# PSUM placement of the token-tile transposes in the expert stage of a fused LRU, MoE and gating kernel

A Trainium2 kernel in raw Bass, reviewed for correctness before it was run.

## The reference

~~~python
import numpy as np
import jax
import jax.numpy as jnp
def _softmax(x, axis=-1):
    return jax.nn.softmax(x, axis=axis)
def _gelu(x):
    return jax.nn.gelu(x, approximate=True)
def _silu(x):
    return jax.nn.silu(x)
def _sigmoid(x):
    return jax.nn.sigmoid(x)
def _layernorm(x, axis=-1, eps=1e-05):
    m = jnp.mean(x, axis=axis, keepdims=True)
    v = jnp.var(x, axis=axis, keepdims=True)
    return (x - m) / jnp.sqrt(v + eps)
def _scatter_add(tgt, idx, src, axis=0):
    return tgt.at[idx].add(src)
def _segment_sum(src, seg, n):
    return jax.ops.segment_sum(src, seg, n)
kernel_name = 'mk_recurrent_d1_jaxref_r8_36e326'
def setup_inputs(seed: int=0):
    np.random.seed(seed)
    _w = jnp.asarray
    def _L0_attn_setup():
        import jax, jax.numpy as jnp
        import numpy as np
        B, T, D_IN, D = (16, 256, 128, 128)
        LN_EPS = 1e-05
        def _lru_forward(x, W_in, b_in, params_log, W_mid, b_mid, w1_w, w1_b, w2_w, w2_b, ln_g, ln_b):
            u = jnp.einsum('btd,edh->ebth', x, W_in) + b_in[:, None, None, :]
            in_r, in_i, o = (u[0], u[1], u[2])
            p = jnp.exp(params_log)
            nu, theta, gamma = (p[0], p[1], p[2])
            lam = jnp.exp(jax.lax.complex(-nu, theta))
            uc = jax.lax.complex(gamma * in_r, gamma * in_i)
            f = jnp.broadcast_to(lam, uc.shape)
            def combine(a, b):
                fa, ua = a
                fb, ub = b
                return (fa * fb, fb * ua + ub)
            _, h = jax.lax.associative_scan(combine, (f, uc), axis=1)
            hidden = jnp.concatenate([h[:, -1, :].real, h[:, -1, :].imag], axis=-1)[None]
            hri = jnp.stack([h.real, h.imag])
            out2 = jnp.einsum('ebtd,edh->ebth', hri, W_mid) + b_mid[:, None, None, :]
            out = out2[0] - out2[1] + o
            y = jax.nn.gelu(out @ w1_w + w1_b, approximate=False)
            y = y @ w2_w + w2_b + out
            mean = jnp.mean(y, axis=-1, keepdims=True)
            var = jnp.var(y, axis=-1, keepdims=True)
            y = (y - mean) * jax.lax.rsqrt(var + LN_EPS) * ln_g + ln_b
            return (y, hidden)
        def _reference_tuple_inner(x, W_in, b_in, params_log, W_mid, b_mid, w1_w, w1_b, w2_w, w2_b, ln_g, ln_b):
            return _lru_forward(x, W_in, b_in, params_log, W_mid, b_mid, w1_w, w1_b, w2_w, w2_b, ln_g, ln_b)
        key = jax.random.key(seed)
        ks = jax.random.split(key, 13)
        s_in = 1.0 / np.sqrt(D_IN)
        s_d = 1.0 / np.sqrt(D)
        x = jax.random.normal(ks[0], (B, T, D_IN), jnp.float32)
        W_in = jax.random.uniform(ks[1], (3, D_IN, D), jnp.float32, -s_in, s_in)
        b_in = jax.random.uniform(ks[2], (3, D), jnp.float32, -s_in, s_in)
        r_min, r_max = (0.9, 0.999)
        u1 = jax.random.uniform(ks[3], (D,), jnp.float32)
        u2 = jax.random.uniform(ks[4], (D,), jnp.float32)
        nu_log = jnp.log(-0.5 * jnp.log(u1 * (r_max ** 2 - r_min ** 2) + r_min ** 2))
        theta_log = jnp.log(u2 * 2.0 * np.pi)
        lam_abs = jnp.exp(-jnp.exp(nu_log))
        gamma_log = jnp.log(jnp.sqrt(1.0 - lam_abs ** 2))
        params_log = jnp.stack([nu_log, theta_log, gamma_log])
        W_mid = jax.random.uniform(ks[5], (2, D, D), jnp.float32, -s_d, s_d)
        b_mid = jax.random.uniform(ks[6], (2, D), jnp.float32, -s_d, s_d)
        w1_w = jax.random.uniform(ks[7], (D, D), jnp.float32, -s_d, s_d)
        w1_b = jax.random.uniform(ks[8], (D,), jnp.float32, -s_d, s_d)
        w2_w = jax.random.uniform(ks[9], (D, D), jnp.float32, -s_d, s_d)
        w2_b = jax.random.uniform(ks[10], (D,), jnp.float32, -s_d, s_d)
        ln_g = jnp.ones((D,), jnp.float32)
        ln_b = jnp.zeros((D,), jnp.float32)
        return {'x': x, 'W_in': W_in, 'b_in': b_in, 'params_log': params_log, 'W_mid': W_mid, 'b_mid': b_mid, 'w1_w': w1_w, 'w1_b': w1_b, 'w2_w': w2_w, 'w2_b': w2_b, 'ln_g': ln_g, 'ln_b': ln_b}
    _L0_attn_in = _L0_attn_setup()
    def _L0_ffn_setup():
        import jax, jax.numpy as jnp
        import numpy as np
        D = 128
        H = 512
        E = 8
        B, N = (2, 256)
        key = jax.random.key(seed)
        ks = jax.random.split(key, 5)
        x = jax.random.normal(ks[0], (B, N, D), dtype=jnp.float32)
        W1 = jax.random.normal(ks[1], (E, D, H), dtype=jnp.float32) / np.sqrt(D)
        W2 = jax.random.normal(ks[2], (E, H, D), dtype=jnp.float32) / np.sqrt(H)
        Wg = jax.random.normal(ks[3], (D, E), dtype=jnp.float32) / np.sqrt(D)
        bg = jax.random.normal(ks[4], (E,), dtype=jnp.float32) * 0.01
        return {'x': x, 'W1': W1, 'W2': W2, 'Wg': Wg, 'bg': bg}
    _L0_ffn_in = _L0_ffn_setup()
    _d = {'L0_attn_x': _L0_attn_in['x'], 'L0_attn_W_in': _L0_attn_in['W_in'], 'L0_attn_b_in': _L0_attn_in['b_in'], 'L0_attn_params_log': _L0_attn_in['params_log'], 'L0_attn_W_mid': _L0_attn_in['W_mid'], 'L0_attn_b_mid': _L0_attn_in['b_mid'], 'L0_attn_w1_w': _L0_attn_in['w1_w'], 'L0_attn_w1_b': _L0_attn_in['w1_b'], 'L0_attn_w2_w': _L0_attn_in['w2_w'], 'L0_attn_w2_b': _L0_attn_in['w2_b'], 'L0_attn_ln_g': _L0_attn_in['ln_g'], 'L0_attn_ln_b': _L0_attn_in['ln_b'], 'L0_ffn_W1': _L0_ffn_in['W1'], 'L0_ffn_W2': _L0_ffn_in['W2'], 'L0_ffn_Wg': _L0_ffn_in['Wg'], 'L0_ffn_bg': _L0_ffn_in['bg']}
    _x0 = _d['L0_attn_x']
    _d['L0_attn_x'] = jax.random.normal(jax.random.fold_in(jax.random.key(seed), 1), (16, 256, 128), dtype=_x0.dtype)
    del _x0
    return _d
def reference(L0_attn_x, L0_attn_W_in, L0_attn_b_in, L0_attn_params_log, L0_attn_W_mid, L0_attn_b_mid, L0_attn_w1_w, L0_attn_w1_b, L0_attn_w2_w, L0_attn_w2_b, L0_attn_ln_g, L0_attn_ln_b, L0_ffn_W1, L0_ffn_W2, L0_ffn_Wg, L0_ffn_bg):
    def _L0_attn_ref(x, W_in, b_in, params_log, W_mid, b_mid, w1_w, w1_b, w2_w, w2_b, ln_g, ln_b):
        import jax, jax.numpy as jnp
        import numpy as np
        B, T, D_IN, D = (16, 256, 128, 128)
        LN_EPS = 1e-05
        def _lru_forward(x, W_in, b_in, params_log, W_mid, b_mid, w1_w, w1_b, w2_w, w2_b, ln_g, ln_b):
            u = jnp.einsum('btd,edh->ebth', x, W_in) + b_in[:, None, None, :]
            in_r, in_i, o = (u[0], u[1], u[2])
            p = jnp.exp(params_log)
            nu, theta, gamma = (p[0], p[1], p[2])
            lam = jnp.exp(jax.lax.complex(-nu, theta))
            uc = jax.lax.complex(gamma * in_r, gamma * in_i)
            f = jnp.broadcast_to(lam, uc.shape)
            def combine(a, b):
                fa, ua = a
                fb, ub = b
                return (fa * fb, fb * ua + ub)
            _, h = jax.lax.associative_scan(combine, (f, uc), axis=1)
            hidden = jnp.concatenate([h[:, -1, :].real, h[:, -1, :].imag], axis=-1)[None]
            hri = jnp.stack([h.real, h.imag])
            out2 = jnp.einsum('ebtd,edh->ebth', hri, W_mid) + b_mid[:, None, None, :]
            out = out2[0] - out2[1] + o
            y = jax.nn.gelu(out @ w1_w + w1_b, approximate=False)
            y = y @ w2_w + w2_b + out
            mean = jnp.mean(y, axis=-1, keepdims=True)
            var = jnp.var(y, axis=-1, keepdims=True)
            y = (y - mean) * jax.lax.rsqrt(var + LN_EPS) * ln_g + ln_b
            return (y, hidden)
        def _reference_tuple_inner(x, W_in, b_in, params_log, W_mid, b_mid, w1_w, w1_b, w2_w, w2_b, ln_g, ln_b):
            return _lru_forward(x, W_in, b_in, params_log, W_mid, b_mid, w1_w, w1_b, w2_w, w2_b, ln_g, ln_b)
        return _reference_tuple_inner(x, W_in, b_in, params_log, W_mid, b_mid, w1_w, w1_b, w2_w, w2_b, ln_g, ln_b)[0]
    def _L0_ffn_ref(x, W1, W2, Wg, bg):
        import jax, jax.numpy as jnp
        import numpy as np
        D = 128
        H = 512
        E = 8
        B, N = (2, 256)
        b, n, d = x.shape
        e = Wg.shape[1]
        xf = x.reshape(b * n, d)
        logits = xf @ Wg + bg
        one_hot = jax.nn.one_hot(jnp.argmax(logits, axis=-1), e, dtype=x.dtype)
        h = jax.nn.gelu(jnp.einsum('td,edh->eth', xf, W1), approximate=True)
        y = jnp.einsum('eth,ehd->etd', h, W2)
        out = jnp.einsum('etd,te->td', y, one_hot)
        return out.reshape(b, n, d)
    x = L0_attn_x
    xn = _layernorm(x, axis=-1)
    s = _L0_attn_ref(xn, L0_attn_W_in, L0_attn_b_in, L0_attn_params_log, L0_attn_W_mid, L0_attn_b_mid, L0_attn_w1_w, L0_attn_w1_b, L0_attn_w2_w, L0_attn_w2_b, L0_attn_ln_g, L0_attn_ln_b)
    g = _silu(_L0_ffn_ref(xn, L0_ffn_W1, L0_ffn_W2, L0_ffn_Wg, L0_ffn_bg))
    x = x + s * g
    return x
_drawn_inputs = setup_inputs
def setup_inputs(seed=0):
    import zlib
    import numpy as np
    out = dict(_drawn_inputs(seed))
    spreads = {'L0_attn_ln_g': (1.0, 0.2), 'L0_attn_ln_b': (0.0, 0.1)}
    factors = {'L0_attn_w1_b': 6.279}
    for name, (base, spread) in spreads.items():
        noise = np.random.default_rng([zlib.crc32(name.encode()), seed]).standard_normal(out[name].shape)
        drawn = base * np.exp(spread * noise) if base else spread * noise
        out[name] = jnp.asarray(drawn.astype(out[name].dtype))
    for name, factor in factors.items():
        out[name] = (out[name] * factor).astype(out[name].dtype)
    return out
~~~

## The kernel before

This version failed with a data race:

~~~text
PsumBankConflict: PSUM bank conflict (core 0): DVE READ(bank0) and the earlier PE WRITE(bank0) both use PSUM bank 0, partitions 0-31, and nothing orders them: the earlier instruction is PE instruction #186 and engine DVE is only synchronized with PE instructions through #185. Two engines may not access one 2048-byte PSUM bank within the same 32-partition quadrant at the same time, reads included and whether or not their bytes overlap (here partitions 0-127 on PE and 0-127 on DVE): the bank is one single-ported RAM per partition and the hardware does not arbitrate. On trn2 the NEFF runs to completion and NRT reports TRAINIUM_NC_ERROR_TYPE_PSUM_COLLISION (NRT_EXEC_COMPLETED_WITH_ERR, code 1004), a colliding read can return corrupted data and a colliding Activation or DVE write is mostly dropped; measured for every pairing of a PE write, an Activation read or write and a DVE read or write in one block, clean across quadrants and across banks. Order the two with a semaphore wait, or put them on different banks. (neuron-cc's scheduler fences such pairs, in a pass concourse does not run; Tile serializes the accesses to each PSUM bank.)
Prior Instruction I-1668 :  PE Matmult wait:S[xs_ld1]>=16 out=[dt.float32@bank0_set+128:[[512, 128], [1, 128]]] in=[dt.float32@ident_set:[[128, 128], [1, 128]], dt.float32@xs_in_set+132:[[528, 128], [1, 128]]] start_tensor_calc=True stop_tensor_calc=True is_transpose=True tile_size=(128, 128) tile_position=(0, 0)  update:S[xsT_done]++1
[cut]
~~~

~~~python
from contextlib import ExitStack
import concourse.bass as bass
from concourse import mybir
P = 128
F32 = mybir.dt.float32
BF16 = mybir.dt.bfloat16
I32 = mybir.dt.int32
ALU = mybir.AluOpType
ACT = mybir.ActivationFunctionType
AX_X = mybir.AxisListType.X
CH = 4
EPS = 1e-5
TWO_PI_HI = 6.28125
TWO_PI_LO = 6.283185307179586 - TWO_PI_HI
def lru_moe(nc, x, W_small, columns, rows, W1, W2, Wg, bg, out):
    B, T, D = x.shape
    _, E, H = W1.shape
    NB = B * T // (P * CH)
    NT = NB * CH
    K = T // CH
    HALF = NB // 2
    BPH = B // 2
    HC = H // P
    NTILE = NT + E - 1
    NTOK = B * T
    RW = D + 4
    RING = 4
    NBLK = 2 * CH
    HEAD = 6
    ROUNDS = (NTILE - 1 - HEAD) // RING
    assert D == P and K * 2 == P and H == 512 and E == 8
    xs_dram = nc.dram_tensor("sorted_rows", (NTILE * P, RW), F32, kind="Internal").ap()
    gate_dram = nc.dram_tensor("gate_rows", (NTOK + RING * P, D), F32, kind="Internal").ap()
    ctx = ExitStack()
    with ctx:
        def sb(name, shape, dt=F32):
            return ctx.enter_context(nc.sbuf_tensor(name, shape, dt))
        def sem(name):
            return ctx.enter_context(nc.semaphore(name))
        bank = [ctx.enter_context(nc.psum_tensor(f"bank{i}", [P, 512], F32)) for i in range(8)]
        x_sb = sb("x_sb", [P, NB, CH, D])
        xn = sb("xn", [P, NT, RW])
        xnT = sb("xnT", [P, CH, NB * P])
        w_small = sb("w_small", [P, 7, D])
        wi, wm, w1s, w2s = w_small[:, 0:3, :], w_small[:, 3:5, :], w_small[:, 5, :], w_small[:, 6, :]
        wg = sb("wg", [P, E])
        up_w = sb("up_w", [P, E * H])
        down_w = sb("down_w", [P, E * HC * D])
        cols_sb = sb("cols_sb", [P, 10])
        plog, bin_c, bmid_c = cols_sb[:, 0:3], cols_sb[:, 3:6], cols_sb[:, 6:8]
        w1b_c, w2b_c = cols_sb[:, 8:9], cols_sb[:, 9:10]
        g_row = sb("g_row", [P, D])
        b_row = sb("b_row", [P, D])
        bg_row = sb("bg_row", [P, E])
        ident = sb("ident", [P, P])
        tri = sb("tri", [P, P], BF16)
        ones_b = sb("ones_b", [P, P], BF16)
        ones_f = sb("ones_f", [P, E * (NT + 1)])
        neg_half = sb("neg_half", [P, NT])
        e_minus = sb("e_minus", [P, E])
        tile_at = sb("tile_at", [P, NTILE])
        fill = sb("fill", [P, RING, RW])
        pexp = sb("pexp", [P, 3])
        mag = sb("mag", [P, 2])
        ang = sb("ang", [P, 8])
        angi = sb("angi", [P, 1], I32)
        cs = sb("cs", [P, 2])
        lam = sb("lam", [P, CH + 1, 2])
        glam = sb("glam", [P, CH + 1, 3])
        phas = sb("phas", [P, 16, 2])
        tmp1 = sb("tmp1", [P, 16])
        vbias = sb("vbias", [P, 2])
        cosk = sb("cosk", [P, K])
        sink = sb("sink", [P, K])
        decay = sb("decay", [P, 512])
        wT = sb("wT", [P, 2, D])
        tv = sb("tv", [P, CH - 1, 2, D])
        v_w = sb("v_w", [P, CH, 2, D])
        b_w = sb("b_w", [P, CH + 1, D])
        c_w = sb("c_w", [P, CH + 1, D])
        m_w = sb("m_w", [P, CH, D])
        wtmp = sb("wtmp", [P, 2, 5 * D])
        bm = sb("bm", [P, 1])
        obias = sb("obias", [P, CH])
        st = sb("st", [P, NT, 6])
        mv = sb("mv", [P, NT, 2])
        veps = sb("veps", [P, NT])
        rstd = sb("rstd", [P, NT])
        lg = sb("lg", [P, NT, E])
        cand = sb("cand", [P, NT, E])
        top = sb("top", [P, NT])
        pick = sb("pick", [P, NT])
        onehot = sb("onehot", [P, E, NT], BF16)
        totals = sb("totals", [P, E, NT])
        cnt = sb("cnt", [P, E])
        cnti = sb("cnti", [P, E], I32)
        aug = sb("aug", [P, E, NT + 1])
        base = sb("base", [P, E, NT + 1])
        posm = sb("posm", [P, E, NT])
        slot_f = sb("slot_f", [P, NT])
        slot = sb("slot", [P, NT], I32)
        tcmp = sb("tcmp", [P, NTILE, E - 1])
        tex_f = sb("tex_f", [P, NTILE])
        tex = sb("tex", [P, NTILE], I32)
        ra = sb("ra", [P, 512])
        rb = sb("rb", [P, 512])
        rc = sb("rc", [P, 512])
        rd = sb("rd", [P, 512])
        gs = sb("gs", [P, 2, 512])
        carry = sb("carry", [P, 2, NB * P])
        outT = sb("outT", [P, 4, 512])
        g1 = sb("g1", [P, 2, 512])
        yT = sb("yT", [P, 2, 512])
        fst = sb("fst", [P, NT, 6])
        fmv = sb("fmv", [P, NT, 2])
        fveps = sb("fveps", [P, NT])
        frstd = sb("frstd", [P, NT])
        s_sb = sb("s_sb", [P, NB, CH, D])
        xs_in = sb("xs_in", [P, RING, RW])
        xsT = sb("xsT", [P, 2, P])
        hid = sb("hid", [P, 2, H])
        hidT = sb("hidT", [P, 2, H])
        th = sb("th", [P, 2, D])
        gate = sb("gate", [P, RING, D])
        token = sb("token", [P, NTILE], I32)
        gate_in = sb("gate_in", [P, NB, CH, D])
        x_in = [sem(f"x_in{i}") for i in range(NB)]
        par_in = sem("par_in")
        win_in = sem("win_in")
        wmid_in = sem("wmid_in")
        row_in = sem("row_in")
        up_in = sem("up_in")
        down_in = sem("down_in")
        const_ready = sem("const_ready")
        pool_step = sem("pool_step")
        dve_step = sem("dve_step")
        act_step = sem("act_step")
        fill_ready = sem("fill_ready")
        filled = sem("filled")
        exp_ready = sem("exp_ready")
        ang_ready = sem("ang_ready")
        cs_ready = sem("cs_ready")
        wT_done = sem("wT_done")
        wT_ready = sem("wT_ready")
        tv_ready = sem("tv_ready")
        vT_done = sem("vT_done")
        v_ready = sem("v_ready")
        bc_ready = sem("bc_ready")
        m_done = sem("m_done")
        m_ready = sem("m_ready")
        stat_ready = sem("stat_ready")
        rstd_ready = sem("rstd_ready")
        xn_ready = sem("xn_ready")
        xT_done = sem("xT_done")
        xT_ready = sem("xT_ready")
        logits_done = sem("logits_done")
        onehot_ready = sem("onehot_ready")
        count_done = sem("count_done")
        slot_ready = sem("slot_ready")
        tex_ready = sem("tex_ready")
        vin_done = sem("vin_done")
        carry_ready = sem("carry_ready")
        o_done = sem("o_done")
        outT_ready = sem("outT_ready")
        w1_done = sem("w1_done")
        g1_ready = sem("g1_ready")
        w2_done = sem("w2_done")
        y_ready = sem("y_ready")
        yT_done = sem("yT_done")
        fstat_ready = sem("fstat_ready")
        frstd_ready = sem("frstd_ready")
        z_ready = sem("z_ready")
        s_ready = sem("s_ready")
        sorted_out = sem("sorted_out")
        xs_ld = [sem(f"xs_ld{i}") for i in range(RING)]
        xsT_done = sem("xsT_done")
        xsT_ready = sem("xsT_ready")
        up_done = sem("up_done")
        hid_ready = sem("hid_ready")
        hidT_done = sem("hidT_done")
        hidT_ready = sem("hidT_ready")
        down_done = sem("down_done")
        th_ready = sem("th_ready")
        gate_ready = sem("gate_ready")
        gate_out = [sem(f"gate_out{i}") for i in range(RING)]
        gate_ld = [sem(f"gate_ld{i}") for i in range(NB)]
        prod_ready = sem("prod_ready")
        sum_ready = sem("sum_ready")
        stored = sem("stored")
        ps_wT = bank[4]
        ps_vT = [bank[5], bank[6]]
        ps_x = [bank[0], bank[1]]
        ps_lg = bank[2]
        ps_rt = bank[3]
        ps_v = [[bank[4], bank[5]], [bank[6], bank[7]]]
        ps_m, ps_mb = bank[0], bank[1]
        ps_o = [bank[0], bank[1]]
        ps_1 = [bank[2], bank[3]]
        ps_2 = [bank[6], bank[7]]
        ps_y = [bank[4], bank[5]]
        ps_xs = bank[0]
        ps_up = [bank[1], bank[2]]
        ps_hT = [bank[3], bank[4]]
        ps_dn = [bank[5], bank[6]]
        x_dram = x.rearrange("b t d -> (b t) d").rearrange("(g p j) d -> g p j d", p=P, j=CH)
        out_dram = out.rearrange("b t d -> (b t) d").rearrange("(g p j) d -> g p j d", p=P, j=CH)
        gate_v = gate_dram[0:NTOK, :].rearrange("(g p j) d -> g p j d", p=P, j=CH)
        def tok(bb, j):
            return xnT[:, j, bb * P:(bb + 1) * P]
        def bk(ap):
            return ap.rearrange("p (b k) -> p b k", k=K)
        def over_b(tab, n=K):
            return tab.unsqueeze(1).broadcast_to([P, BPH, n])
        block = ctx.enter_context(nc.Block())
        @block.sync
        def _(sp):
            for bb in range(NB):
                sp.dma_start(x_sb[:, bb, :, :], x_dram[bb]).then_inc(x_in[bb], 16)
            sp.wait_ge(fill_ready, 1)
            rounds = NTILE // RING
            whole = rounds * RING * P
            for u in range(RING):
                sp.dma_start(xs_dram[0:whole, :].rearrange("(i u p) c -> u p i c", u=RING, p=P)[u],
                             fill[:, u, :].unsqueeze(1).broadcast_to([P, rounds, RW])).then_inc(filled, 16)
            sp.dma_start(xs_dram[whole:NTILE * P, :].rearrange("(u p) c -> p u c", p=P),
                         fill[:, 0:NTILE - rounds * RING, :]).then_inc(filled, 16)
            sp.dma_start(up_w[:, :], W1.rearrange("d e h -> d (e h)")).then_inc(up_in, 16)
            sp.dma_start(down_w[:, :], W2.rearrange("p e c d -> p (e c d)")).then_inc(down_in, 16)
            sp.wait_ge(sorted_out, 16 * NT)
            def load(t, r):
                sp.dma_start(xs_in[:, r, :], xs_dram[bass.ds(t * P, P), :]).then_inc(xs_ld[r], 16)
            for t in range(RING):
                load(t, t)
            rounds = NTILE // RING - 1
            with sp.Fori(0, rounds) as i:
                for u in range(RING):
                    sp.wait_ge(xsT_ready, i * RING + u + 1)
                    load(i * RING + u + RING, u)
            for t in range((rounds + 1) * RING, NTILE):
                sp.wait_ge(xsT_ready, t - RING + 1)
                load(t, t % RING)
            for r in range(RING):
                sp.wait_ge(gate_out[r], 16 * ((NTILE - r + RING - 1) // RING))
            for bb in range(NB):
                sp.dma_start(gate_in[:, bb, :, :], gate_v[bb]).then_inc(gate_ld[bb], 16)
            for bb in range(NB):
                sp.wait_ge(sum_ready, bb + 1)
                sp.dma_start(out_dram[bb], x_sb[:, bb, :, :]).then_inc(stored, 16)
            sp.wait_ge(stored, 16 * NB)
        @block.gpsimd
        def _(pool):
            count = [0]
            def link(ins):
                count[0] += 1
                ins.then_inc(pool_step, 1)
                pool.wait_ge(pool_step, count[0])
            nc.gpsimd.memset(neg_half[:], -0.5)
            nc.gpsimd.memset(tri[:], 1.0)
            nc.gpsimd.memset(ones_b[:], 1.0)
            nc.gpsimd.memset(ones_f[:], 1.0)
            nc.gpsimd.memset(fill[:], 0.0)
            nc.gpsimd.memset(carry[:], 0.0)
            link(nc.gpsimd.memset(ident[:], 0.0))
            nc.gpsimd.affine_select(out=ident[:], in_=ident[:], compare_op=ALU.not_equal, fill=1.0,
                                    base=0, pattern=[[1, P]], channel_multiplier=-1)
            nc.gpsimd.affine_select(out=tri[:], in_=tri[:], compare_op=ALU.is_gt, fill=0.0,
                                    base=0, pattern=[[1, P]], channel_multiplier=-1)
            nc.gpsimd.iota(e_minus[:], pattern=[[1, E]], base=-E, channel_multiplier=0,
                           allow_small_or_imprecise_dtypes=True)
            nc.gpsimd.iota(tile_at[:], pattern=[[P, NTILE]], base=0, channel_multiplier=0,
                           allow_small_or_imprecise_dtypes=True)
            nc.gpsimd.iota(xn[:, :, D:RW].bitcast(I32), pattern=[[P * CH, NB], [1, CH], [0, RW - D]],
                           base=0, channel_multiplier=CH).then_inc(const_ready, 1)
            nc.gpsimd.iota(fill[:, :, D:RW].bitcast(I32), pattern=[[P, RING], [0, RW - D]],
                           base=NTOK, channel_multiplier=1).then_inc(fill_ready, 1)
            for bb in range(NB):
                n = slice(bb * CH, (bb + 1) * CH)
                pool.wait_ge(stat_ready, bb + 1)
                link(nc.gpsimd.tensor_scalar(veps[:, n], mv[:, n, 1], EPS, None, ALU.add))
                nc.gpsimd.tensor_tensor(rstd[:, n], veps[:, n], neg_half[:, n], ALU.pow).then_inc(rstd_ready, 1)
            pool.wait_ge(filled, 16 * (RING + 1))
            pool.wait_ge(slot_ready, 1)
            for n in range(NT):
                nc.gpsimd.indirect_dma_start(out=xs_dram, out_offset=bass.IndirectOffsetOnAxis(ap=slot[:, n:n + 1], axis=0),
                                             in_=xn[:, n, :], in_offset=None).then_inc(sorted_out, 16)
            def affine(b):
                hf, j = divmod(b, CH)
                z = s_sb[:, hf * HALF:(hf + 1) * HALF, j, :]
                pool.wait_ge(z_ready, b + 1)
                link(nc.gpsimd.tensor_tensor(z, z, g_row[:].unsqueeze(1).broadcast_to([P, HALF, D]), ALU.mult))
                nc.gpsimd.tensor_tensor(z, z, b_row[:].unsqueeze(1).broadcast_to([P, HALF, D]),
                                        ALU.add).then_inc(s_ready, 1)
            pool.wait_ge(row_in, 16 * 3)
            link(nc.gpsimd.tensor_scalar(g_row[:], g_row[:], 0.5, None, ALU.mult))
            link(nc.gpsimd.tensor_scalar(b_row[:], b_row[:], 0.5, None, ALU.mult))
            for b in range(NBLK):
                pool.wait_ge(fstat_ready, b + 1)
                n = slice(b * HALF, (b + 1) * HALF)
                link(nc.gpsimd.tensor_scalar(fveps[:, n], fmv[:, n, 1], EPS, None, ALU.add))
                nc.gpsimd.tensor_tensor(frstd[:, n], fveps[:, n], neg_half[:, n], ALU.pow).then_inc(frstd_ready, 1)
                if b >= 1:
                    affine(b - 1)
            affine(NBLK - 1)
            for t in range(NTILE):
                pool.wait_ge(gate_ready, t + 1)
                nc.gpsimd.indirect_dma_start(out=gate_dram, out_offset=bass.IndirectOffsetOnAxis(ap=token[:, t:t + 1], axis=0),
                                             in_=gate[:, t % RING, :], in_offset=None).then_inc(gate_out[t % RING], 16)
            for bb in range(NB):
                pool.wait_ge(prod_ready, bb + 1)
                nc.gpsimd.tensor_tensor(x_sb[:, bb, :, :], x_sb[:, bb, :, :], gate_in[:, bb, :, :],
                                        ALU.add).then_inc(sum_ready, 1)
        @block.scalar
        def _(act):
            act.dma_start(cols_sb[:, :], columns).then_inc(par_in, 16)
            act.dma_start(w_small[:, 0:3, :], W_small[:, 0:3, :]).then_inc(win_in, 16)
            act.dma_start(wg[:, :], Wg).then_inc(win_in, 16)
            act.dma_start(w_small[:, 3:7, :], W_small[:, 3:7, :]).then_inc(wmid_in, 16)
            act.dma_start(bg_row[:, :], bg.rearrange("(a d) -> a d", a=1).broadcast_to([P, E])).then_inc(row_in, 16)
            act.dma_start(g_row[:, :], rows[0:1, :].broadcast_to([P, D])).then_inc(row_in, 16)
            act.dma_start(b_row[:, :], rows[1:2, :].broadcast_to([P, D])).then_inc(row_in, 16)
            act.wait_ge(par_in, 16)
            nc.scalar.activation(pexp[:], plog, ACT.Exp).then_inc(act_step, 1)
            act.wait_ge(act_step, 1)
            nc.scalar.activation(mag[:, 0:1], pexp[:, 0:1], ACT.Exp, scale=-1.0)
            nc.scalar.activation(mag[:, 1:2], pexp[:, 0:1], ACT.Exp, scale=-float(CH)).then_inc(exp_ready, 1)
            act.wait_ge(ang_ready, 1)
            nc.scalar.activation(cs[:], ang[:, 4:6], ACT.Sin).then_inc(cs_ready, 1)
            act.wait_ge(wT_done, 1)
            nc.scalar.copy(wT[:, :, :], ps_wT[:, 0:2 * D]).then_inc(wT_ready, 1)
            def evac_x(bb):
                act.wait_ge(xT_done, bb + 1)
                nc.scalar.copy(xnT[:, :, bb * P:(bb + 1) * P],
                               ps_x[bb % 2][:, :].rearrange("p (j c) -> p j c", j=CH)).then_inc(xT_ready, 1)
            for bb in range(NB):
                evac_x(bb)
            act.wait_ge(vT_done, 1)
            nc.scalar.copy(v_w[:, 1:3, :, :], ps_vT[0][:, :])
            nc.scalar.copy(v_w[:, 3, :, :], ps_vT[1][:, 0:2 * D]).then_inc(v_ready, 1)
            for b in range(NBLK + 1):
                if b < NBLK:
                    act.wait_ge(o_done, b + 1)
                    if b >= 4:
                        act.wait_ge(y_ready, b - 3)
                    nc.scalar.activation(outT[:, b % 4, :], ps_o[b % 2][:, :], ACT.Identity,
                                         bias=obias[:, b % CH:b % CH + 1]).then_inc(outT_ready, 1)
                if b >= 1:
                    k = b - 1
                    act.wait_ge(w1_done, k + 1)
                    if k >= 2:
                        act.wait_ge(w2_done, k - 1)
                    nc.scalar.activation(g1[:, k % 2, :], ps_1[k % 2][:, :], ACT.Gelu,
                                         bias=w1b_c[:, 0:1]).then_inc(g1_ready, 1)
            def hidden(t, s):
                r2 = s % 2
                act.wait_ge(up_done, t + 1)
                if s >= 2:
                    act.wait_ge(hidT_done, t - 1)
                nc.scalar.activation(hid[:, r2, :], ps_up[r2][:, :], ACT.Gelu_apprx_tanh).then_inc(hid_ready, 1)
            def tanh(t, s):
                r2 = s % 2
                act.wait_ge(down_done, t + 1)
                nc.scalar.activation(th[:, r2, :], ps_dn[r2][:, 0:D], ACT.Tanh, scale=0.5).then_inc(th_ready, 1)
            def step(t, s):
                if s < NTILE:
                    hidden(t, s)
                if s >= 2:
                    tanh(t - 2, s - 2)
            for t in range(HEAD):
                step(t, t)
            with act.Fori(0, ROUNDS) as i:
                for u in range(RING):
                    step(i * RING + HEAD + u, HEAD + u)
            for t in range(HEAD + ROUNDS * RING, NTILE + 2):
                step(t, t)
        @block.vector
        def _(dve):
            count = [0]
            def mark(ins):
                count[0] += 1
                ins.then_inc(dve_step, 1)
            def settle():
                dve.wait_ge(dve_step, count[0])
            def link(ins):
                mark(ins)
                settle()
            V = nc.vector
            pl, ql = lambda l: lam[:, l, 0:1], lambda l: lam[:, l, 1:2]
            def cmul(dst, a, b):
                mark(V.tensor_tensor(tmp1[:, 0:2], a, b, ALU.mult))
                mark(V.tensor_tensor(tmp1[:, 2:3], a[:, 0:1], b[:, 1:2], ALU.mult))
                link(V.tensor_tensor(tmp1[:, 3:4], a[:, 1:2], b[:, 0:1], ALU.mult))
                mark(V.tensor_tensor(dst[:, 0:1], tmp1[:, 0:1], tmp1[:, 1:2], ALU.subtract))
                link(V.tensor_tensor(dst[:, 1:2], tmp1[:, 2:3], tmp1[:, 3:4], ALU.add))
            dve.wait_ge(exp_ready, 1)
            link(V.tensor_scalar(ang[:, 0:1], pexp[:, 1:2], 1.0 / 6.283185307179586, None, ALU.mult))
            link(V.tensor_copy(angi[:], ang[:, 0:1]))
            link(V.tensor_copy(ang[:, 1:2], angi[:]))
            link(V.scalar_tensor_tensor(out=ang[:, 2:3], in0=ang[:, 1:2], scalar=-TWO_PI_HI, in1=pexp[:, 1:2],
                                        op0=ALU.mult, op1=ALU.add))
            link(V.scalar_tensor_tensor(out=ang[:, 3:4], in0=ang[:, 1:2], scalar=-TWO_PI_LO, in1=ang[:, 2:3],
                                        op0=ALU.mult, op1=ALU.add))
            link(V.tensor_scalar(ang[:, 4:5], ang[:, 3:4], 3.1415925, -3.1415925, ALU.min, ALU.max))
            link(V.tensor_scalar(ang[:, 6:7], ang[:, 4:5], -1.0, None, ALU.mult))
            link(V.tensor_tensor(ang[:, 7:8], ang[:, 4:5], ang[:, 6:7], ALU.max))
            V.tensor_scalar(ang[:, 5:6], ang[:, 7:8], -1.0, 1.5707963267948966,
                            ALU.mult, ALU.add).then_inc(ang_ready, 1)
            def stats(bb):
                dve.wait_ge(x_in[bb], 16)
                for j in range(CH):
                    mark(V.bn_stats(st[:, bb * CH + j, :], x_sb[:, bb, j, :]))
                settle()
                for j in range(CH):
                    last = V.bn_aggr(mv[:, bb * CH + j, :], st[:, bb * CH + j, :])
                last.then_inc(stat_ready, 1)
            def normalise(bb):
                dve.wait_ge(rstd_ready, bb + 1)
                for j in range(CH):
                    n = bb * CH + j
                    last = V.tensor_scalar(xn[:, n, 0:D], x_sb[:, bb, j, :], mv[:, n, 0:1], rstd[:, n:n + 1],
                                           ALU.subtract, ALU.mult)
                last.then_inc(xn_ready, 1)
            stats(0)
            for bb in range(1, NB):
                stats(bb)
                normalise(bb - 1)
            normalise(NB - 1)
            dve.wait_ge(cs_ready, 1)
            mark(V.memset(lam[:, 0, 0:1], 1.0))
            mark(V.memset(lam[:, 0, 1:2], 0.0))
            mark(V.tensor_scalar(pl(1), cs[:, 1:2], mag[:, 0:1], None, ALU.mult))
            mark(V.tensor_scalar(ql(1), cs[:, 0:1], mag[:, 0:1], None, ALU.mult))
            mark(V.tensor_copy(phas[:, 8, 0:1], cs[:, 1:2]))
            link(V.tensor_copy(phas[:, 8, 1:2], cs[:, 0:1]))
            for l in range(1, CH):
                cmul(lam[:, l + 1, :], lam[:, l, :], lam[:, 1, :])
            dve.wait_ge(wT_ready, 1)
            for l in range(1, CH):
                mark(V.tensor_scalar(wtmp[:, 0, l * D:(l + 1) * D], wT[:, 1, :], ql(l), None, ALU.mult))
                link(V.tensor_scalar(wtmp[:, 1, l * D:(l + 1) * D], wT[:, 1, :], pl(l), None, ALU.mult))
                V.scalar_tensor_tensor(out=tv[:, l - 1, 0, :], in0=wT[:, 0, :], scalar=pl(l),
                                       in1=wtmp[:, 0, l * D:(l + 1) * D], op0=ALU.mult, op1=ALU.subtract)
                last = V.scalar_tensor_tensor(out=tv[:, l - 1, 1, :], in0=wT[:, 0, :], scalar=ql(l),
                                              in1=wtmp[:, 1, l * D:(l + 1) * D], op0=ALU.mult, op1=ALU.add)
            last.then_inc(tv_ready, 1)
            dve.wait_ge(logits_done, 1)
            dve.wait_ge(row_in, 16 * 3)
            dve.wait_ge(const_ready, 1)
            link(V.tensor_tensor(lg[:], ps_lg[:, 0:NT * E].rearrange("p (n e) -> p n e", e=E),
                                 bg_row[:].unsqueeze(1).broadcast_to([P, NT, E]), ALU.add))
            link(V.tensor_reduce(top[:], lg[:], AX_X, ALU.max))
            link(V.tensor_tensor(cand[:], lg[:], top[:].unsqueeze(2).broadcast_to([P, NT, E]), ALU.is_equal))
            link(V.tensor_tensor(cand[:], cand[:], e_minus[:].unsqueeze(1).broadcast_to([P, NT, E]), ALU.mult))
            link(V.tensor_reduce(pick[:], cand[:], AX_X, ALU.min))
            V.tensor_tensor(onehot[:], pick[:].unsqueeze(1).broadcast_to([P, E, NT]),
                            e_minus[:].unsqueeze(2).broadcast_to([P, E, NT]), ALU.is_equal).then_inc(onehot_ready, 1)
            dve.wait_ge(count_done, 1)
            before = ps_rt[:, 0:E * NT].rearrange("p (e n) -> p e n", e=E)
            mark(V.tensor_copy(aug[:, :, 1:NT + 1], ps_rt[:, E * NT:2 * E * NT].rearrange("p (e n) -> p e n", e=E)))
            settle()
            link(V.tensor_reduce(cnt[:], aug[:, :, 1:NT + 1], AX_X, ALU.add))
            link(V.tensor_scalar(cnti[:], cnt[:], float(P - 1), None, ALU.add))
            link(V.tensor_scalar(cnti[:], cnti[:], 7, 7, ALU.logical_shift_right, ALU.logical_shift_left))
            mark(V.memset(aug[:, 0, 0:1], 0.0))
            link(V.tensor_tensor(aug[:, 1:E, 0], cnti[:, 0:E - 1], cnt[:, 0:E - 1], ALU.subtract))
            link(V.tensor_tensor_scan(base[:].rearrange("p e n -> p (e n)"), ones_f[:],
                                      aug[:].rearrange("p e n -> p (e n)"), 0.0, ALU.mult, ALU.add))
            link(V.tensor_tensor(posm[:], before, base[:, :, 0:NT], ALU.add))
            link(V.tensor_tensor(posm[:], posm[:], onehot[:], ALU.mult))
            link(V.tensor_reduce(slot_f[:], posm[:].rearrange("p e n -> p n e"), AX_X, ALU.add))
            V.tensor_copy(slot[:], slot_f[:]).then_inc(slot_ready, 1)
            link(V.tensor_tensor(tcmp[:], tile_at[:].unsqueeze(2).broadcast_to([P, NTILE, E - 1]),
                                 base[:, 1:E, 0].unsqueeze(1).broadcast_to([P, NTILE, E - 1]), ALU.is_ge))
            link(V.tensor_reduce(tex_f[:], tcmp[:], AX_X, ALU.add))
            V.tensor_scalar(tex[:], tex_f[:], float(H), None, ALU.mult).then_inc(tex_ready, 1)
            link(V.tensor_reduce(tmp1[:, 4:6], lam[:, 0:CH, :].rearrange("p l c -> p c l"), AX_X, ALU.add))
            cmul(vbias[:, 0:2], bin_c[:, 0:2], tmp1[:, 4:6])
            cmul(phas[:, 9, :], phas[:, 8, :], phas[:, 8, :])
            cmul(phas[:, 0, :], phas[:, 9, :], phas[:, 9, :])
            mark(V.memset(cosk[:, 0:1], 1.0))
            link(V.memset(sink[:, 0:1], 0.0))
            n, s = 1, 0
            while n < K:
                c_n, s_n = phas[:, s, 0:1], phas[:, s, 1:2]
                mark(V.tensor_scalar(ra[:, 0:n], sink[:, 0:n], s_n, None, ALU.mult))
                link(V.tensor_scalar(rb[:, 0:n], sink[:, 0:n], c_n, None, ALU.mult))
                mark(V.scalar_tensor_tensor(out=sink[:, n:2 * n], in0=cosk[:, 0:n], scalar=s_n, in1=rb[:, 0:n],
                                            op0=ALU.mult, op1=ALU.add))
                link(V.scalar_tensor_tensor(out=cosk[:, n:2 * n], in0=cosk[:, 0:n], scalar=c_n, in1=ra[:, 0:n],
                                            op0=ALU.mult, op1=ALU.subtract))
                if 2 * n < K:
                    cmul(phas[:, s + 1, :], phas[:, s, :], phas[:, s, :])
                n, s = 2 * n, s + 1
            link(V.tensor_scalar(decay[:], ones_f[:, 0:1].broadcast_to([P, 512]), mag[:, 1:2], None, ALU.mult))
            link(V.memset(bk(decay[:])[:, :, 0:1], 0.0))
            dve.wait_ge(wmid_in, 16)
            mark(V.tensor_scalar(glam[:, :, 0:2], lam[:, :, :], pexp[:, 2:3], None, ALU.mult))
            settle()
            link(V.tensor_scalar(glam[:, :, 2:3], glam[:, :, 1:2], -1.0, None, ALU.mult))
            for l in range(CH + 1):
                mark(V.tensor_scalar(wtmp[:, 0, l * D:(l + 1) * D], wm[:, 1, :], glam[:, l, 1:2], None, ALU.mult))
                mark(V.tensor_scalar(wtmp[:, 1, l * D:(l + 1) * D], wm[:, 1, :], glam[:, l, 0:1], None, ALU.mult))
            settle()
            for l in range(CH + 1):
                V.scalar_tensor_tensor(out=b_w[:, l, :], in0=wm[:, 0, :], scalar=glam[:, l, 0:1],
                                       in1=wtmp[:, 0, l * D:(l + 1) * D], op0=ALU.mult, op1=ALU.subtract)
                last = V.scalar_tensor_tensor(out=c_w[:, l, :], in0=wm[:, 0, :], scalar=glam[:, l, 2:3],
                                              in1=wtmp[:, 1, l * D:(l + 1) * D], op0=ALU.mult, op1=ALU.subtract)
            last.then_inc(bc_ready, 1)
            link(V.tensor_tensor(bm[:], bmid_c[:, 0:1], bmid_c[:, 1:2], ALU.subtract))
            link(V.tensor_tensor(bm[:], bm[:], bin_c[:, 2:3], ALU.add))
            def recurrence(hf):
                vr, vi = ps_v[hf][0], ps_v[hf][1]
                br, bi = vbias[:, 0:1], vbias[:, 1:2]
                dve.wait_ge(vin_done, hf + 1)
                if hf:
                    dve.wait_ge(carry_ready, hf)
                for dst, src, b, tab in ((ra, vr, br, cosk), (rb, vi, bi, sink), (rc, vi, bi, cosk), (rd, vr, br, sink)):
                    mark(V.scalar_tensor_tensor(out=bk(dst[:]), in0=bk(src[:]), scalar=b, in1=over_b(tab[:]),
                                                op0=ALU.add, op1=ALU.mult))
                settle()
                mark(V.tensor_tensor(ra[:], ra[:], rb[:], ALU.add))
                mark(V.tensor_tensor(rc[:], rc[:], rd[:], ALU.subtract))
                settle()
                mark(V.tensor_tensor_scan(gs[:, 0, :], decay[:], ra[:], 0.0, ALU.mult, ALU.add))
                link(V.tensor_tensor_scan(gs[:, 1, :], decay[:], rc[:], 0.0, ALU.mult, ALU.add))
                for dst, c, tab in ((ra, 0, cosk), (rb, 1, sink), (rc, 0, sink), (rd, 1, cosk)):
                    mark(V.tensor_tensor(bk(dst[:]), bk(gs[:, c, :]), over_b(tab[:]), ALU.mult))
                settle()
                cols = slice(hf * 512, (hf + 1) * 512)
                V.tensor_tensor(bk(carry[:, 0, cols])[:, :, 1:K], bk(ra[:])[:, :, 0:K - 1],
                                bk(rb[:])[:, :, 0:K - 1], ALU.subtract)
                last = V.tensor_tensor(bk(carry[:, 1, cols])[:, :, 1:K], bk(rc[:])[:, :, 0:K - 1],
                                       bk(rd[:])[:, :, 0:K - 1], ALU.add)
                last.then_inc(carry_ready, 1)
            recurrence(0)
            dve.wait_ge(m_done, 1)
            V.tensor_tensor(m_w[:, 0, :], ps_m[:, 0:D], wi[:, 2, :], ALU.add)
            V.tensor_copy(m_w[:, 1:CH, :], ps_m[:, D:CH * D])
            V.tensor_tensor_scan(obias[:], ones_f[:, 0:CH], ps_mb[:, 0:CH], bm[:, 0:1],
                                 ALU.mult, ALU.add).then_inc(m_ready, 1)
            recurrence(1)
            for b in range(2, NBLK + 4):
                k = b - 2
                if k < NBLK:
                    dve.wait_ge(w2_done, k + 1)
                    if k >= 2:
                        dve.wait_ge(yT_done, k - 1)
                    V.scalar_tensor_tensor(out=yT[:, k % 2, :], in0=ps_2[k % 2][:, :], scalar=w2b_c[:, 0:1],
                                           in1=outT[:, k % 4, :], op0=ALU.add, op1=ALU.add).then_inc(y_ready, 1)
                k = b - 4
                if k >= 0:
                    hf, j = divmod(k, CH)
                    dve.wait_ge(frstd_ready, k + 1)
                    for q in range(HALF):
                        n = k * HALF + q
                        last = V.tensor_scalar(s_sb[:, hf * HALF + q, j, :], ps_y[k % 2][:, q * P:(q + 1) * P],
                                               fmv[:, n, 0:1], frstd[:, n:n + 1], ALU.subtract, ALU.mult)
                    last.then_inc(z_ready, 1)
                k = b - 3
                if 0 <= k < NBLK:
                    dve.wait_ge(yT_done, k + 1)
                    for q in range(HALF):
                        mark(V.bn_stats(fst[:, k * HALF + q, :], ps_y[k % 2][:, q * P:(q + 1) * P]))
                    settle()
                    for q in range(HALF):
                        last = V.bn_aggr(fmv[:, k * HALF + q, :], fst[:, k * HALF + q, :])
                    last.then_inc(fstat_ready, 1)
            def evac_x(t, s):
                dve.wait_ge(xsT_done, t + 1)
                V.tensor_copy(token[:, bass.ds(t, 1)], xs_in[:, s % RING, D:D + 1].bitcast(I32))
                V.tensor_copy(xsT[:, s % 2, :], ps_xs[:, (s % RING) * P:(s % RING + 1) * P]).then_inc(xsT_ready, 1)
            def evac_h(t, s):
                r2 = s % 2
                dve.wait_ge(hidT_done, t + 1)
                V.tensor_copy(hidT[:, r2, :], ps_hT[r2][:, :]).then_inc(hidT_ready, 1)
            def silu2(t, s, rnd):
                dve.wait_ge(th_ready, t + 1)
                if s >= RING:
                    dve.wait_ge(gate_out[s % RING], rnd * 16)
                V.scalar_tensor_tensor(out=gate[:, s % RING, :], in0=th[:, s % 2, :], scalar=1.0,
                                       in1=ps_dn[s % 2][:, 0:D], op0=ALU.add, op1=ALU.mult).then_inc(gate_ready, 1)
            def step(t, s, rnd):
                if s + 1 < NTILE:
                    evac_x(t + 1, s + 1)
                if 0 <= s - 1 < NTILE:
                    evac_h(t - 1, s - 1)
                if s >= 2:
                    silu2(t - 2, s - 2, rnd)
            evac_x(0, 0)
            for t in range(HEAD):
                step(t, t, (t - 2) // RING)
            with dve.Fori(0, ROUNDS) as i:
                for u in range(RING):
                    step(i * RING + HEAD + u, HEAD + u, i + (HEAD + u - 2) // RING)
            for t in range(HEAD + ROUNDS * RING, NTILE + 2):
                step(t, t, (t - 2) // RING)
            for bb in range(NB):
                dve.wait_ge(gate_ld[bb], 16)
                dve.wait_ge(s_ready, NBLK)
                V.tensor_tensor(gate_in[:, bb, :, :], gate_in[:, bb, :, :], s_sb[:, bb, :, :],
                                ALU.mult).then_inc(prod_ready, 1)
        @block.tensor
        def _(pe):
            mm, tr = nc.tensor.matmul, nc.tensor.transpose
            pe.wait_ge(const_ready, 1)
            pe.wait_ge(win_in, 16 * 2)
            tr(ps_wT[:, 0:D], wi[:, 0, :], ident[:])
            tr(ps_wT[:, D:2 * D], wi[:, 1, :], ident[:]).then_inc(wT_done, 1)
            def logits(bb):
                pe.wait_ge(xT_ready, bb + 1)
                for j in range(CH):
                    n = bb * CH + j
                    last = mm(ps_lg[:, n * E:(n + 1) * E], tok(bb, j), wg[:], start=True, stop=True)
                return last
            for bb in range(NB):
                pe.wait_ge(xn_ready, bb + 1)
                for j in range(CH):
                    last = tr(ps_x[bb % 2][:, j * P:(j + 1) * P], xn[:, bb * CH + j, 0:D], ident[:])
                last.then_inc(xT_done, 1)
                if bb >= 1:
                    logits(bb - 1)
            logits(NB - 1).then_inc(logits_done, 1)
            pe.wait_ge(tv_ready, 1)
            for i in range(2 * (CH - 1)):
                l, c = divmod(i, 2)
                last = tr(ps_vT[i // 4][:, (i % 4) * D:(i % 4 + 1) * D], tv[:, l, c, :], ident[:])
            last.then_inc(vT_done, 1)
            pe.wait_ge(onehot_ready, 1)
            hot = onehot[:].rearrange("p e n -> p (e n)")
            mm(ps_rt[:, 0:E * NT], tri[:], hot, start=True, stop=True)
            mm(ps_rt[:, E * NT:2 * E * NT], ones_b[:], hot, start=True, stop=True).then_inc(count_done, 1)
            pe.wait_ge(v_ready, 1)
            for hf in range(2):
                for c in range(2):
                    for i in range(CH):
                        w = wi[:, c, :] if i == CH - 1 else v_w[:, CH - 1 - i, c, :]
                        last = mm(ps_v[hf][c][:, :], w, xnT[:, i, hf * 512:(hf + 1) * 512],
                                  start=(i == 0), stop=(i == CH - 1))
                last.then_inc(vin_done, 1)
            pe.wait_ge(bc_ready, 1)
            pe.wait_ge(wT_ready, 1)
            mm(ps_m[:, :], wT[:, 0, :], b_w[:, 0:CH, :].rearrange("p l d -> p (l d)"), start=True, stop=False)
            mm(ps_m[:, :], wT[:, 1, :], c_w[:, 0:CH, :].rearrange("p l d -> p (l d)"), start=False, stop=True)
            for l in range(CH):
                mm(ps_mb[:, l:l + 1], b_w[:, l, :], bin_c[:, 0:1], start=True, stop=False)
                last = mm(ps_mb[:, l:l + 1], c_w[:, l, :], bin_c[:, 1:2], start=False, stop=True)
            last.then_inc(m_done, 1)
            pe.wait_ge(m_ready, 1)
            def out_block(b):
                hf, j = divmod(b, CH)
                cols = slice(hf * 512, (hf + 1) * 512)
                if b >= 2:
                    pe.wait_ge(outT_ready, b - 1)
                for i in range(j + 1):
                    mm(ps_o[b % 2][:, :], m_w[:, j - i, :], xnT[:, i, cols], start=(i == 0), stop=False)
                pe.wait_ge(carry_ready, hf + 1)
                mm(ps_o[b % 2][:, :], b_w[:, j + 1, :], carry[:, 0, cols], start=False, stop=False)
                mm(ps_o[b % 2][:, :], c_w[:, j + 1, :], carry[:, 1, cols], start=False, stop=True).then_inc(o_done, 1)
            for b in range(NBLK + 3):
                if b < NBLK:
                    out_block(b)
                k = b - 1
                if 0 <= k < NBLK:
                    pe.wait_ge(outT_ready, k + 1)
                    mm(ps_1[k % 2][:, :], w1s, outT[:, k % 4, :], start=True, stop=True).then_inc(w1_done, 1)
                k = b - 2
                if 0 <= k < NBLK:
                    pe.wait_ge(g1_ready, k + 1)
                    if k < 2:
                        pe.wait_ge(carry_ready, 2)
                    else:
                        pe.wait_ge(y_ready, k - 1)
                    mm(ps_2[k % 2][:, :], w2s, g1[:, k % 2, :], start=True, stop=True).then_inc(w2_done, 1)
                k = b - 3
                if 0 <= k < NBLK:
                    pe.wait_ge(y_ready, k + 1)
                    if k >= 2:
                        pe.wait_ge(z_ready, k - 1)
                    for q in range(HALF):
                        last = tr(ps_y[k % 2][:, q * P:(q + 1) * P], yT[:, k % 2, q * P:(q + 1) * P], ident[:])
                    last.then_inc(yT_done, 1)
            pe.wait_ge(tex_ready, 1)
            pe.wait_ge(up_in, 16)
            pe.wait_ge(down_in, 16)
            pe.wait_ge(outT_ready, NBLK)
            pe.wait_ge(g1_ready, NBLK)
            pe.wait_ge(z_ready, NBLK)
            def transpose_x(t, s, rnd):
                r = s % RING
                pe.wait_ge(xs_ld[r], rnd * 16 + 16)
                tr(ps_xs[:, r * P:(r + 1) * P], xs_in[:, r, 0:D], ident[:]).then_inc(xsT_done, 1)
            def expert(t):
                return pe.value_load(tex[0:1, bass.ds(t, 1)], min_val=0, max_val=(E - 1) * H)
            def up(t, s):
                e = expert(t)
                pe.wait_ge(xsT_ready, t + 1)
                mm(ps_up[s % 2][:, :], xsT[:, s % 2, :], up_w[:, bass.ds(e, H)], start=True, stop=True).then_inc(up_done, 1)
            def transpose_h(t, s):
                pe.wait_ge(hid_ready, t + 1)
                for c in range(HC):
                    last = tr(ps_hT[s % 2][:, c * P:(c + 1) * P], hid[:, s % 2, c * P:(c + 1) * P], ident[:])
                last.then_inc(hidT_done, 1)
            def down(t, s):
                e = expert(t)
                pe.wait_ge(hidT_ready, t + 1)
                if s >= 2:
                    pe.wait_ge(gate_ready, t - 1)
                for c in range(HC):
                    last = mm(ps_dn[s % 2][:, 0:D], hidT[:, s % 2, c * P:(c + 1) * P],
                              down_w[:, bass.ds(e + c * D, D)], start=(c == 0), stop=(c == HC - 1))
                last.then_inc(down_done, 1)
            def step(t, s, rnd):
                if s + 1 < NTILE:
                    transpose_x(t + 1, s + 1, rnd)
                if s < NTILE:
                    up(t, s)
                if 0 <= s - 1 < NTILE:
                    transpose_h(t - 1, s - 1)
                if s >= 2:
                    down(t - 2, s - 2)
            transpose_x(0, 0, 0)
            for t in range(HEAD):
                step(t, t, (t + 1) // RING)
            with pe.Fori(0, ROUNDS) as i:
                for u in range(RING):
                    step(i * RING + HEAD + u, HEAD + u, i + (HEAD + u + 1) // RING)
            for t in range(HEAD + ROUNDS * RING, NTILE + 2):
                step(t, t, (t + 1) // RING)
def kernel(L0_attn_x, L0_attn_W_in, L0_attn_b_in, L0_attn_params_log, L0_attn_W_mid, L0_attn_b_mid,
           L0_attn_w1_w, L0_attn_w1_b, L0_attn_w2_w, L0_attn_w2_b, L0_attn_ln_g, L0_attn_ln_b,
           L0_ffn_W1, L0_ffn_W2, L0_ffn_Wg, L0_ffn_bg):
    import numpy as np
    import concourse.bacc as bacc
    from concourse.bass_utils import run_bass_kernel_spmd
    E, H, D = L0_ffn_W2.shape
    laid_out = {
        "x": L0_attn_x,
        "w_small": np.concatenate([L0_attn_W_in, L0_attn_W_mid, L0_attn_w1_w[None], L0_attn_w2_w[None]]
                                  ).transpose(1, 0, 2),
        "columns": np.concatenate([L0_attn_params_log, L0_attn_b_in, L0_attn_b_mid, L0_attn_w1_b[None],
                                   L0_attn_w2_b[None]]).transpose(1, 0),
        "rows": np.stack([L0_attn_ln_g, L0_attn_ln_b]),
        "w1": np.asarray(L0_ffn_W1).transpose(1, 0, 2),
        "w2": np.asarray(L0_ffn_W2).reshape(E, H // P, P, D).transpose(2, 0, 1, 3),
        "wg": L0_ffn_Wg,
        "bg": L0_ffn_bg,
    }
    nc = bacc.Bacc("TRN2", target_bir_lowering=False, num_devices=1)
    arrays, args = {}, []
    for name, value in laid_out.items():
        a = np.ascontiguousarray(value)
        arrays[f"{name}_dram"] = a
        args.append(nc.dram_tensor(f"{name}_dram", a.shape, mybir.dt.from_np(a.dtype), kind="ExternalInput").ap())
    out = nc.dram_tensor("out_dram", L0_attn_x.shape, F32, kind="ExternalOutput").ap()
    lru_moe(nc, *args, out)
    r = run_bass_kernel_spmd(nc, [arrays], core_ids=[0])
    return r.results[0]["out_dram"]
~~~

## The change

The expert stage software-pipelines 39 sorted token tiles: load, transpose, up projection, GELU, transpose, down projection, gated scatter. The transposed token tile used to rotate through four column slots of one PSUM bank. The change gives it two whole banks, bank 0 and bank 7, alternated by tile parity. The tensor engine can then transpose tile t+1 while the vector engine drains tile t.

~~~diff
--- before.py
+++ after.py
@@ -197,9 +197,9 @@
         ps_o = [bank[0], bank[1]]
         ps_1 = [bank[2], bank[3]]
         ps_2 = [bank[6], bank[7]]
         ps_y = [bank[4], bank[5]]
-        ps_xs = bank[0]
+        ps_xs = [bank[0], bank[7]]
         ps_up = [bank[1], bank[2]]
         ps_hT = [bank[3], bank[4]]
         ps_dn = [bank[5], bank[6]]
         x_dram = x.rearrange("b t d -> (b t) d").rearrange("(g p j) d -> g p j d", p=P, j=CH)
@@ -567,9 +567,9 @@
                     last.then_inc(fstat_ready, 1)
             def evac_x(t, s):
                 dve.wait_ge(xsT_done, t + 1)
                 V.tensor_copy(token[:, bass.ds(t, 1)], xs_in[:, s % RING, D:D + 1].bitcast(I32))
-                V.tensor_copy(xsT[:, s % 2, :], ps_xs[:, (s % RING) * P:(s % RING + 1) * P]).then_inc(xsT_ready, 1)
+                V.tensor_copy(xsT[:, s % 2, :], ps_xs[s % 2][:, 0:P]).then_inc(xsT_ready, 1)
             def evac_h(t, s):
                 r2 = s % 2
                 dve.wait_ge(hidT_done, t + 1)
                 V.tensor_copy(hidT[:, r2, :], ps_hT[r2][:, :]).then_inc(hidT_ready, 1)
@@ -687,9 +687,9 @@
             pe.wait_ge(z_ready, NBLK)
             def transpose_x(t, s, rnd):
                 r = s % RING
                 pe.wait_ge(xs_ld[r], rnd * 16 + 16)
-                tr(ps_xs[:, r * P:(r + 1) * P], xs_in[:, r, 0:D], ident[:]).then_inc(xsT_done, 1)
+                tr(ps_xs[s % 2][:, 0:P], xs_in[:, r, 0:D], ident[:]).then_inc(xsT_done, 1)
             def expert(t):
                 return pe.value_load(tex[0:1, bass.ds(t, 1)], min_val=0, max_val=(E - 1) * H)
             def up(t, s):
                 e = expert(t)
~~~

## The check

The check is the build for the chip, then a run in the instruction-level simulator with its race detector on. The run must end, and the outputs must be finite and agree with the reference within bounds. The ways it can end:

A. it passes
B. a data race: two accesses to the same memory (SBUF, PSUM or DRAM) that nothing orders, a PSUM bank conflict among them
C. a semaphore race: a wait that different increments can meet, or an increment or clear that is not ordered with a wait and can change what the wait sees
D. deadlock or hang: instructions wait on each other for ever, whether the build finds the cycle, the simulator stops, or the run times out
E. NaN or inf turns up in an output or on the way
F. wrong values: finite, but they differ from the reference by more than the check allows
G. a read of memory that was never written or still holds another tile's data, or an access out of bounds
H. the build refuses the kernel: no space, an operand or instruction that the hardware rules do not allow, or a check of the builder such as low-precision accumulation
I. the chip stops the program with an error

## The review, before the run

Sizes: NB=8, NT=32, NTILE=39, RING=4, HEAD=6, ROUNDS=8. The unrolled head covers steps 0–5, the loop 6–37 and the tail 38–40.

**Reuse of the two banks (highest risk).** `transpose_x(t+1)` writes `ps_xs[(t+1) % 2]`. The last reader of that bank is `evac_x(t-1)`. PE ran `up(t-1)` one step earlier, with `pe.wait_ge(xsT_ready, t + 1)` evaluated for tile t-1, so `xsT_ready >= t` already holds and that copy is finished. The read that may overlap is `evac_x(t)`, which sits in the other bank. That overlap is the pair reported before the change, PE writing tile 1 while DVE read tile 0. It now falls on banks 7 and 0. The Trainium skill's "PSUM — Partial Sum Buffer" page says different banks may be accessed together.

**Parity inside the loop.** There s = 6+u and t = 4i+6+u, so s and t agree mod 2 and mod 4. Writer and reader both use `s % 2`, with columns `0:P` on both sides.

**First use of the banks.**
- Bank 0 was `ps_o[0]`, read by ACT; `pe.wait_ge(outT_ready, NBLK)` covers it.
- Bank 7 was `ps_2[1]` and `ps_v[1][1]`, both read by DVE. PE's last `pe.wait_ge(y_ready, k + 1)` reaches 8, and `z_ready >= NBLK` comes later on DVE.
- No other expert-stage buffer uses bank 0 or 7: up has 1, 2; hT has 3, 4; down has 5, 6.

**Other PSUM pairs.**
- `up(t+2)` follows `transpose_h(t)`, which waits for `hid_ready >= t+1`.
- `transpose_h(t+2)` follows `down(t)`, which waits for `hidT_ready >= t+1`.
- `down(t+2)` waits for `gate_ready >= t+1`. `silu2` itself waits for `th_ready`, so both readers of `ps_dn` are done and do not read it together.

**SBUF reuse.**
- `xsT`: `evac_x(t+2)` waits for `transpose_x(t+2)`, issued after `up(t)` on PE. The skill's "TensorE: Matmul & The Clock Gate" page says matmuls complete in order.
- `hid`: guarded by `hidT_done`.
- `hidT`: `evac_h(t+2)` waits for a transpose issued after `down(t)`.
- `th`: ordered through `gate_ready`, then `down_done`.
- `xs_in`: a reload waits for `evac_x` of the tile four back, after both the transpose and the token copy.
- `gate`: guarded by `gate_out`.

**Counts.**
- SP loads 4 + 32 + 3 = 39 tiles.
- PE's ring round is `(t+1)//4`, matching `i + (HEAD + u + 1) // RING`.
- `silu2` waits for 16·(t//4), which is 16·(i+1) in the loop.
- Final `gate_out` waits are 160, 160, 160, 144 for 10, 10, 10, 9 tiles.
- Each ring semaphore has one DMA in flight, so no wait can be met by a different transfer.

**Deadlock.** `up(t)` needs DVE step t-1 to start, which needs PE, ACT and DVE through step t-2. `down(t-2)` needs `evac_h(t-2)` in DVE step t-1, whose producers are in PE step t-1. No cycle exists.

**DRAM.** Padding rows of tile t go to NTOK + (t%4)·128 + p. Tiles sharing these rows are four apart and ordered through `gate_out`. Every real token is scattered once, so `gate_dram[0:NTOK]` is fully written before `gate_v` is read.

**Numerics.**
- The chunked recurrence, rotation tables, `b_w`/`c_w` signs, cumulative `obias` and halved affine against `(th + 1) * dn` all match the reference.
- Slot arithmetic: exclusive prefix, padding to 128, at most 39 tiles. Expert offsets e·512 fit both weight layouts.
- Token ids stay below 2^24, so the int copy is exact.

**Least trusted place.** No version shown has had its values compared. The doubtful value is `V.tensor_copy(angi[:], ang[:, 0:1])`: it must round to nearest, since truncation would make the clamp at 3.1415925 ruin every θ above π. The loop bodies past the first tiles are also unproven by the earlier run, but their counts close above. The build reached simulation with the same operand kinds.

Chances: A 88%, B 3%, C 1%, D 2%, E 1%, F 4%, G 0.5%, H 0.3%, I 0.2%.

Forecast: A

## The result

The version passed the check.

## Why

**The earlier run decides the main point.** It stopped on bank 0. The tool named a PE transpose into `bank0_set+128` that reads `xs_in_set+132` after `wait:S[xs_ld1]>=16`. With RW = 132 this is ring slot 1, and the first-round wait makes it tile 1. The racing DVE read of bank 0 was synchronized with PE only through #185. In code order the transpose of tile 0 stands directly before that of tile 1, so the read fits `evac_x(0)`. Disjoint columns did not help, because the tool's unit is one bank within one 32-partition quadrant, "whether or not their bytes overlap".

**The same overlap now falls on two banks.** `transpose_x` writes `ps_xs[s % 2][:, 0:P]` and `evac_x` reads `ps_xs[s % 2][:, 0:P]`. Tile 0 uses bank 0 and tile 1 uses bank 7. The PE write of tile t+1 may still run beside the DVE read of tile t, without sharing a bank.

**Reuse two tiles later is ordered by a wait that already stood there.** In PE code order, `up(t-1)` stands in step t-1, and step t opens with the transpose of tile t+1. `up(t-1)` ran `pe.wait_ge(xsT_ready, t + 1)` with its own t, so `xsT_ready >= t` held. The increment is on the copy out of PSUM, so `evac_x(t-1)`, the last reader of that bank, is done. For tile 2, `up(0)` waits for `xsT_ready >= 1`, which is `evac_x(0)`.

**Parity survives the loop.** In the body s = 6+u and t = 4i+6+u, so both agree mod 2. Because RING is even, the bank still alternates across the back edge. With an odd RING, the last tile of one trip and the first of the next would share a bank and the old conflict would return there (not run).

**The choice of bank 7 matters.** During the expert stage `ps_up` holds banks 1 and 2, `ps_hT` 3 and 4, `ps_dn` 5 and 6. Any of these six as the second bank would put transposes beside accesses that `xsT_ready` does not order (not run).

**The handover from the previous stage is covered.** Bank 7 was `ps_2[1]`, read by DVE. Bank 0 was `ps_o[0]`, read by ACT. Before the first transpose, PE passes `pe.wait_ge(outT_ready, NBLK)` and `pe.wait_ge(z_ready, NBLK)`, and its last `pe.wait_ge(y_ready, k + 1)` reached 8.

**Indices on both sides changed together.** Had the reader kept `(s % RING) * P` as its column start, tiles with s % RING other than 0 would have been read from columns their transpose did not write (not run).

**Values.** The run before the change ended in a race report, so the pass is the first evidence shown for the values. It fits a round-to-nearest copy into `angi` in the simulator. Truncation would leave angles above π to be clamped at 3.1415925.

**Not settled.** The pass does not give the error margins. It does not show whether one bank with an added wait would also have passed, nor which of the stage-entry waits are strictly needed.

## On a chip

The bank separation should carry over: the Trainium skill's "PSUM — Partial Sum Buffer" page reports pairs of engines on different banks running clean on trn2. Left open are, among others, the rounding of the fp32 to int32 copy into `angi`, for which nothing shown gives the chip's behaviour, and the accuracy of the chip's activation tables against the check's bounds.

## The review in hindsight

The forecast was right. The deciding step was to name the exact overlapping pair of the earlier report, the PE write of tile 1 against the DVE read of tile 0, and to show that it "now falls on banks 7 and 0". The review then closed the other half, reuse after two tiles, with the `xsT_ready` wait in `up(t-1)`. It did not treat two banks as enough by themselves.

It also checked what a bank move tends to upset: the earlier users of bank 7, the other expert-stage banks, and the parity of s and t inside the loop.

Its doubt about the copy into `angi` was reasonable, since no page or run shown gave the rounding. The pass answers it for the simulator only. The review found that s and t agree mod 2, which already carries the alternation across the back edge; it left unsaid that this agreement rests on RING being even.

## What to carry to other kernels

Treat a PSUM bank within a quadrant as one resource: separate column slots in a bank do not let PE write while DVE reads. When a buffer is split over two banks, check at least three things. The overlapping pair must land on different banks on every trip, the back edge included; the reuse two steps later must follow a wait on the last reader's completion; and the new bank's earlier and concurrent users must be finished or elsewhere. Change the writer's and the reader's index together.
